# A change to a kernel

A Trainium2 kernel in Tile for eight cores. Each change is traced through the code before it is run; then its result is given, and at the end why.

## The inputs

From the reference program:

~~~python
kernel_name = 'mk_adj_resnorm_d4_adj_256_89f9fb'
~~~

The reference program's inputs, by name, type and shape, before any split over the cores:

~~~text
x: bfloat16 [16, 1024, 256]
adj: bfloat16 [16, 1024, 1024]
L0_gnn_W_q: bfloat16 [256, 256]
L0_gnn_W_k: bfloat16 [256, 256]
L0_gnn_W_v: bfloat16 [256, 256]
L0_gnn_W_e: bfloat16 [8, 1]
L0_gnn_W_o: bfloat16 [256, 256]
L1_gnn_gamma: bfloat16 [256]
L1_gnn_beta: bfloat16 [256]
L1_gnn_W_self: bfloat16 [256, 256]
L1_gnn_W_neigh: bfloat16 [256, 256]
L2_gnn_W_rel: bfloat16 [256, 256]
L2_gnn_b_rel: bfloat16 [256]
L2_gnn_W_root: bfloat16 [256, 256]
L2_gnn_ln_gamma: bfloat16 [256]
L2_gnn_ln_beta: bfloat16 [256]
L3_gnn_eps: bfloat16 [1]
L3_gnn_W1: bfloat16 [256, 512]
L3_gnn_b1: bfloat16 [512]
L3_gnn_W2: bfloat16 [512, 256]
L3_gnn_b2: bfloat16 [256]
~~~

## The kernel

This version passes the check below.

~~~python
from collections import deque
from contextlib import ExitStack
import concourse.bass as bass
from concourse import mybir
from concourse.masks import make_identity
from concourse.replica_groups import get_cc_xor_peer_info
BF = mybir.dt.bfloat16
F32 = mybir.dt.float32
I32 = mybir.dt.int32
ACT = mybir.ActivationFunctionType
ALU = mybir.AluOpType
PSUM = bass.MemoryType.PSUM
BIG = 1e30
EPS = 1e-5
NB, T, D, H, HD = 2, 8, 256, 8, 32
IB = 256
DVE_HEADS = ((), ())
def input_shard_spec():
    ax = ("core_a", "core_b", "hbm")
    return {"x": (ax, None, None), "adj": (ax, None, None)}
def kernel(tc, ins, outs):
    with ExitStack() as es:
        _body(tc, tc.nc, ins, outs, es)
def _body(tc, nc, ins, outs, es):
    nc.scalar.preload_act_table_set("natural_log_exp_and_others")
    const = es.enter_context(tc.tile_pool(name="const", bufs=1))
    sb = es.enter_context(tc.tile_pool(name="sb", bufs=2))
    small = es.enter_context(tc.tile_pool(name="small", bufs=4))
    ps_ = es.enter_context(tc.tile_pool(name="ps", bufs=1, space=PSUM))
    def bank(shape, dt, tag="mm"):
        return ps_.tile(shape, dt, name=tag, tag=tag, bufs={"sc": 5, "mm": 3}[tag])
    xnat = [const.tile([128, T, D], BF, name=f"x0_{b}") for b in range(NB)]
    nat = {}
    def load_x(b):
        nc.sync.dma_start(out=xnat[b][:], in_=ins["x"][b].rearrange("(p t) f -> p t f", t=T))
    def load_adj(b, c):
        nat[b, c] = sb.tile([128, 2, 1024], BF, name="nat", tag="nat", bufs=3)
        nc.sync.dma_start(out=nat[b, c][:], in_=ins["adj"][b].rearrange("(p t) j -> p t j", t=T)[:, 2 * c : 2 * c + 2, :])
    def load_w(name, kt, cols, eng, temp=False):
        w = sb.tile([128, kt, cols], BF, name="P", tag="P", bufs=8) if temp else const.tile([128, kt, cols], BF, name="w_" + name)
        eng.dma_start(out=w[:], in_=ins[name].rearrange("(k p) o -> p k o", p=128))
        return w
    load_x(0)
    we_b = const.tile([128, H], BF, name="we_b")
    nc.scalar.dma_start(out=we_b[:], in_=ins["L0_gnn_W_e"].rearrange("h o -> (o h)").partition_broadcast(128))
    wk, wq = (load_w("L0_gnn_W_" + c, 2, D, nc.scalar, True) for c in "kq")
    load_adj(0, 0)
    wv = load_w("L0_gnn_W_v", 2, D, nc.scalar, True)
    load_adj(0, 1)
    wo = load_w("L0_gnn_W_o", 2, D, nc.sync, True)
    load_adj(0, 2)
    warm = sb.tile([128, 512], BF, name="P", tag="P", bufs=8)
    nc.gpsimd.memset(warm[:], 0.0)
    ident = const.tile([128, 128], BF, name="ident")
    make_identity(nc, ident[:])
    pow2 = const.tile([128, H], F32, name="pow2")
    for h in range(H):
        nc.gpsimd.memset(pow2[:, h : h + 1], float(1 << h))
    eps_t = const.tile([128, 1], F32, name="eps_t")
    nc.gpsimd.memset(eps_t[:], EPS)
    vx = [const.tile([128, T, H, HD + 1], BF, name=f"vx{b}") for b in range(NB)]
    for b in range(NB):
        nc.gpsimd.memset(vx[b][:, :, :, HD : HD + 1], 1.0)
    wef = const.tile([128, H], F32, name="wef")
    neg = const.tile([128, H], F32, name="neg")
    sgn = const.tile([128, H], F32, name="sgn")
    mask = const.tile([128, 1], F32, name="mask")
    maski = const.tile([128, 1], I32, name="maski")
    diag = const.tile([128, H, 128], BF, name="diag")
    def edge_weights():
        nc.vector.tensor_copy(out=wef[:], in_=we_b[:])
        nc.vector.tensor_scalar(out=neg[:], in0=wef[:], scalar1=0.0, scalar2=None, op0=ALU.is_lt)
        nc.vector.tensor_scalar(out=sgn[:], in0=neg[:], scalar1=-2.0, scalar2=1.0, op0=ALU.mult, op1=ALU.add)
        nc.vector.tensor_tensor(out=neg[:], in0=neg[:], in1=pow2[:], op=ALU.mult)
        nc.vector.reduce_sum(out=mask[:], in_=neg[:], axis=mybir.AxisListType.X)
        nc.vector.tensor_copy(out=maski[:], in_=mask[:])
        nc.vector.tensor_tensor(out=wef[:], in0=wef[:], in1=sgn[:], op=ALU.mult)
        nc.vector.tensor_scalar(out=wef[:], in0=wef[:], scalar1=1e-20, scalar2=None, op0=ALU.max)
        nc.vector.tensor_tensor(out=wef[:], in0=wef[:], in1=sgn[:], op=ALU.mult)
        for h in range(H):
            nc.vector.tensor_scalar(out=diag[:, h, :], in0=ident[:], scalar1=wef[:, h : h + 1], scalar2=None, op0=ALU.mult)
    def signs(eng, heads):
        v = eng.value_load(maski[0:1, 0:1], min_val=0, max_val=255)
        return {h: eng.snap((v >> h) & 1, min_val=0, max_val=1) for h in heads}
    wT = {}
    def w_transpose(nm, w, eng, tag="sc"):
        ps = bank([128, 2, D], BF, tag)
        for kt in range(2):
            for ot in range(2):
                nc.tensor.transpose(ps[:, kt, ot * 128 : (ot + 1) * 128], w[:, ot, kt * 128 : (kt + 1) * 128], ident[:])
        wT[nm] = const.tile([128, 2, D], BF, name=f"wT{nm}")
        eng(out=wT[nm][:], in_=ps[:])
    adjT = [const.tile([128, T, 1024], BF, name=f"adjT{b}") for b in range(NB)]
    qT = [const.tile([128, 2, 1024], BF, name=f"qT{b}") for b in range(NB)]
    kT = [const.tile([128, 2, 1024], BF, name=f"kT{b}") for b in range(NB)]
    s_in = [const.tile([128, T], F32, name=f"s_in{b}") for b in range(NB)]
    s_out = [const.tile([128, T], F32, name=f"s_out{b}") for b in range(NB)]
    apn = {}
    for b in range(NB):
        nc.gpsimd.memset(s_out[b][:], 0.0)
    xT = [None] * NB
    def cp(e, out, in_):
        (nc.scalar.copy if e == "A" else nc.vector.tensor_copy)(out=out, in_=in_)
    def x_transpose(b, tag, e):
        xT[b] = sb.tile([128, 2, 1024], BF, name="xT", tag="xT", bufs=1)
        for f in range(2):
            ps = bank([128, 1024], BF, tag)
            for t in range(T):
                nc.tensor.transpose(ps[:, t * 128 : (t + 1) * 128], xnat[b][:, t, f * 128 : (f + 1) * 128], ident[:])
            cp(e[f], xT[b][:, f, :], ps[:])
    def proj(b, nm, hg, ih, tag, e):
        dst = (qT if nm == "q" else kT)[b]
        ps = bank([128, 512], F32, tag)
        sl = slice(ih * 512, (ih + 1) * 512)
        for k in range(2):
            nc.tensor.matmul(ps[:], wT[nm][:, k, hg * 128 : (hg + 1) * 128], xT[b][:, k, sl], start=(k == 0), stop=(k == 1))
        if nm == "k":
            cp(e, dst[:, hg, sl], ps[:])
        elif e == "A":
            nc.scalar.mul(out=dst[:, hg, sl], in_=ps[:], mul=HD**-0.5)
        else:
            nc.vector.tensor_scalar(out=dst[:, hg, sl], in0=ps[:], scalar1=HD**-0.5, scalar2=None, op0=ALU.mult)
    def vproj(b, j2, tag, e):
        ps = bank([128, 2, D], F32, tag)
        for u in range(2):
            for k in range(2):
                jt = j2 * 2 + u
                nc.tensor.matmul(ps[:, u, :], xT[b][:, k, jt * 128 : (jt + 1) * 128], wT["v"][:, k, :], start=(k == 0), stop=(k == 1))
        cp(e, vx[b][:, j2 * 2 : j2 * 2 + 2, :, 0:HD], ps[:].rearrange("p u (h d) -> p u h d", d=HD))
    def adj_T(b, c, u, tag, e):
        ps = bank([128, T, 128], BF, tag)
        for tj in range(T):
            nc.tensor.transpose(ps[:, tj, :], nat[b, c][:, u, bass.DynSlice(tj, 128, T)], ident[:])
        t = 2 * c + u
        cp(e, adjT[b][:, :, t * 128 : (t + 1) * 128], ps[:])
    def adj_mask(b, c, u, pool_an):
        if u == 0:
            apn[b, c] = sb.tile([128, 2, T, IB], BF, name="apn", tag="apn", bufs=2)
        src = adjT[b][:, :, (2 * c + u) * 128 : (2 * c + u + 1) * 128]
        us = slice(u * 128, (u + 1) * 128)
        m = sb.tile([128, T, 128], BF, name="msk", tag="msk", bufs=2)
        nc.vector.tensor_scalar(out=m[:], in0=src, scalar1=0.0, scalar2=-BIG, op0=ALU.is_equal, op1=ALU.mult)
        nc.vector.tensor_tensor(out=apn[b, c][:, 0, :, us], in0=src, in1=m[:], op=ALU.add)
        (nc.gpsimd if pool_an else nc.vector).tensor_tensor(out=apn[b, c][:, 1, :, us], in0=src, in1=m[:], op=ALU.subtract)
    def pool_sum(dst, src, n, length):
        t = sb.tile([128, 1024], F32, name="tree", tag="tree", bufs=1)
        v = t[:, 0 : n * length // 2].rearrange("p (n l) -> p n l", n=n)
        half = length // 2
        nc.gpsimd.tensor_tensor(out=v, in0=src[:, :, 0:half], in1=src[:, :, half:length], op=ALU.add)
        while half > 2:
            half //= 2
            nc.gpsimd.tensor_tensor(out=v[:, :, 0:half], in0=v[:, :, 0:half], in1=v[:, :, half : 2 * half], op=ALU.add)
        nc.gpsimd.tensor_tensor(out=dst, in0=v[:, :, 0], in1=v[:, :, 1], op=ALU.add)
    def degrees(b, c):
        pool_sum(s_in[b][:, 2 * c : 2 * c + 2], nat[b, c][:], 2, 1024)
        z = small.tile([128, T], F32, name="dg", tag="dg")
        pool_sum(z[:], adjT[b][:, :, c * 256 : (c + 1) * 256], T, 256)
        nc.gpsimd.tensor_tensor(out=s_out[b][:], in0=z[:], in1=s_out[b][:], op=ALU.add)
    def inv_sqrt(dst, sg, n):
        z = small.tile([128, n], F32, name="z", tag=f"z{n}")
        nc.vector.tensor_scalar(out=z[:], in0=dst, scalar1=0.0, scalar2=None, op0=ALU.is_equal)
        nc.vector.tensor_tensor(out=dst, in0=dst, in1=z[:], op=ALU.add)
        nc.vector.tensor_scalar(out=z[:], in0=z[:], scalar1=-sg, scalar2=sg, op0=ALU.mult, op1=ALU.add)
        yield
        nc.scalar.activation(out=dst, in_=dst, func=ACT.Ln)
        nc.scalar.activation(out=dst, in_=dst, func=ACT.Exp, scale=-0.5)
        yield
        nc.vector.tensor_tensor(out=dst, in0=dst, in1=z[:], op=ALU.mult)
    att = {}
    rs = [const.tile([128, 4, 2, 2, 4], F32, name=f"rs{b}") for b in range(NB)]
    def attention(b):
        pend = deque()
        def av(n):
            while len(pend) > n:
                ib, hg, jp, r, p, acc = pend.popleft()
                for u in range(2):
                    for it in range(2):
                        first = jp == 0 and u == 0 and r == 0 and it == 0
                        last = jp == 3 and u == 1 and r == 3 and it == 1
                        if first:
                            acc.append(bank([128, 2, 4, HD + 1], F32, "mm"))
                        nc.tensor.matmul(acc[0][:, it, r, :], p[:, u, it * 128 : (it + 1) * 128], vx[b][:, jp * 2 + u, hg * 4 + r, :],
                                         start=first, stop=last, skip_group_check=True)
                if jp == 3 and r == 3:
                    w = rs[b][:, ib, hg, :, :]
                    nc.vector.reciprocal(out=w, in_=acc[0][:, :, :, HD])
                    nc.vector.tensor_tensor(out=att[b, ib][:, :, hg * 128 : (hg + 1) * 128].rearrange("p t (h d) -> p t h d", d=HD),
                                            in0=acc[0][:, :, :, 0:HD], in1=w.unsqueeze(3).to_broadcast([128, 2, 4, HD]), op=ALU.mult)
        for ib in range(4):
            isl = slice(ib * IB, (ib + 1) * IB)
            att[b, ib] = sb.tile([128, 2, D], BF, name="att", tag="att", bufs=3)
            for hg in range(2):
                acc = []
                for jp in range(4):
                    j0 = jp * 2
                    lag = len(pend)
                    sc = [None] * 4
                    def bias(r, sel):
                        return apn[b, ib][:, bass.ds(sel[hg * 4 + r], 1), j0 : j0 + 2, :].rearrange("p o j i -> p (o j) i")
                    for r in range(4):
                        sc[r] = bank([128, 2, IB], F32, "sc")
                        if r not in DVE_HEADS[b]:
                            nc.tensor.matmul(sc[r][:], diag[:, hg * 4 + r, :], bias(r, sel_pe), start=True, stop=False, skip_group_check=True)
                        if r < 3:
                            lag -= 1
                            av(max(lag, 2))
                    for u in range(2):
                        for r in range(4):
                            nc.tensor.matmul(sc[r][:, u, :], kT[b][32 * r : 32 * r + 32, hg, (j0 + u) * 128 : (j0 + u + 1) * 128],
                                             qT[b][32 * r : 32 * r + 32, hg, isl], start=(u == 0 and r in DVE_HEADS[b]), stop=(u == 1),
                                             tile_position=(32 * r, 0), skip_group_check=True)
                    av(2)
                    for r in range(4):
                        h = hg * 4 + r
                        if r in DVE_HEADS[b]:
                            nc.vector.scalar_tensor_tensor(out=sc[r][:], in0=bias(r, sel_dve), scalar=wef[:, h : h + 1], in1=sc[r][:], op0=ALU.mult, op1=ALU.add)
                    for r in range(4):
                        p = sb.tile([128, 2, IB], BF, name="P", tag="P", bufs=8)
                        nc.scalar.activation(out=p[:], in_=sc[r][:], func=ACT.Exp)
                        pend.append((ib, hg, jp, r, p, acc))
                    yield
        av(0)
        yield
    def ln(y, xo, xh=None):
        n = 2 if xh is None else 4
        st = small.tile([128, 2, 6], F32, name="st", tag="st")
        mv = small.tile([128, 2, 2], F32, name="mv", tag="mv")
        ve = small.tile([128, 4], F32, name="ve", tag="ve")
        nmr = small.tile([128, 2], F32, name="nmr", tag="nmr")
        for u in range(2):
            nc.vector.bn_stats(out=st[:, u, :], in_=y[:, u, :])
            nc.vector.bn_aggr(out=mv[:, u, :], in_=st[:, u, :])
        nc.vector.tensor_scalar(out=ve[:, 0:2], in0=mv[:, :, 1], scalar1=EPS, scalar2=None, op0=ALU.add)
        if xh is not None:
            nc.vector.reciprocal(out=ve[:, 2:4], in_=ve[:, 0:2])
            nc.vector.tensor_tensor(out=ve[:, 2:4], in0=ve[:, 2:4], in1=mv[:, :, 1], op=ALU.mult)
            nc.vector.tensor_scalar(out=ve[:, 2:4], in0=ve[:, 2:4], scalar1=EPS, scalar2=None, op0=ALU.add)
        yield
        nc.scalar.activation(out=ve[:, 0:n], in_=ve[:, 0:n], func=ACT.Ln)
        nc.scalar.activation(out=ve[:, 0:n], in_=ve[:, 0:n], func=ACT.Exp, scale=-0.5)
        yield
        nc.vector.scalar_tensor_tensor(out=nmr[:], in0=mv[:, :, 0], scalar=-1.0, in1=ve[:, 0:2], op0=ALU.mult, op1=ALU.mult)
        for u in range(2):
            nc.vector.tensor_scalar(out=xo[:, u, :], in0=y[:, u, :], scalar1=ve[:, u : u + 1], scalar2=nmr[:, u : u + 1], op0=ALU.mult, op1=ALU.add)
        if xh is not None:
            for u in range(2):
                nc.vector.tensor_scalar(out=xh[:, u, :], in0=xo[:, u, :], scalar1=ve[:, 2 + u : 3 + u], scalar2=None, op0=ALU.mult)
    class Lazy(dict):
        def __init__(self, tag, shape, bufs):
            self.tag, self.shape, self.bufs = tag, shape, bufs
        def __missing__(self, b):
            self[b] = sb.tile(self.shape, BF, name=self.tag, tag=self.tag, bufs=self.bufs)
            return self[b]
    xs = Lazy("xs", [128, T, D], 2)
    hT = Lazy("hT", [128, 2, 1024], 2)
    us = [Lazy("us", [128, T, D], 3) for _ in range(2)]
    W = {}
    done = set()
    chains = []
    def start(ch):
        next(ch)
        chains.append(ch)
    def tsl(c):
        return slice(2 * c, 2 * c + 2)
    def new(tag, dt, bufs):
        return sb.tile([128, 2, D], dt, name=tag, tag=tag, bufs=bufs)
    def to_T(b, c, src, g, be, e):
        ps = bank([128, 2, 256], BF)
        for f in range(2):
            for u in range(2):
                nc.tensor.transpose(ps[:, f, u * 128 : (u + 1) * 128], src[:, u, f * 128 : (f + 1) * 128], ident[:])
        for f in range(2):
            dst = hT[b][:, f, c * 256 : (c + 1) * 256]
            if e == "A":
                nc.scalar.activation(out=dst, in_=ps[:, f, :], func=ACT.Identity, scale=g[:, f : f + 1], bias=be[:, f : f + 1])
            else:
                nc.vector.tensor_scalar(out=dst, in0=ps[:, f, :], scalar1=g[:, f : f + 1], scalar2=be[:, f : f + 1], op0=ALU.mult, op1=ALU.add)
    def weight_mm(ps, b, c, w, start=True, stop=True):
        for u in range(2):
            t = 2 * c + u
            for k in range(2):
                nc.tensor.matmul(ps[:, u, :], hT[b][:, k, t * 128 : (t + 1) * 128], w[:, k, :], start=start and k == 0, stop=stop and k == 1)
    def post(b, c):
        ps = bank([128, 2, 256], BF)
        for f in range(2):
            for u in range(2):
                nc.tensor.transpose(ps[:, f, u * 128 : (u + 1) * 128], att[b, c][:, u, f * 128 : (f + 1) * 128], ident[:])
        aT = sb.tile([128, 2, 256], BF, name="aT", tag="aT")
        nc.vector.tensor_copy(out=aT[:], in_=ps[:])
        isq = inv_sqrt(s_in[b][:, 2 * c : 2 * c + 2], 1.0, 2)
        next(isq)
        yield -0.3
        ps = bank([128, 2, D], F32)
        for u in range(2):
            for k in range(2):
                nc.tensor.matmul(ps[:, u, :], aT[:, k, u * 128 : (u + 1) * 128], wT["o"][:, k, :], start=(k == 0), stop=(k == 1))
        y, xh = new("y", F32, 3), new("xh", BF, 3)
        nc.vector.tensor_tensor(out=y[:], in0=ps[:], in1=xnat[b][:, tsl(c), :], op=ALU.add)
        next(isq)
        l = ln(y, xs[b][:, tsl(c), :], xh)
        next(l)
        yield -0.55
        yield -0.01
        next(l)
        next(isq, None)
        yield -0.05
        next(l, None)
        yield -0.05
        to_T(b, c, xh, W["g1"], W["be1"], "D")
        yield -0.3
        ps = bank([128, 2, D], F32)
        weight_mm(ps, b, c, W["wn"])
        for u in range(2):
            t = 2 * c + u
            nc.vector.tensor_scalar(out=us[0][b][:, t, :], in0=ps[:, u, :], scalar1=s_in[b][:, t : t + 1], scalar2=None, op0=ALU.mult)
        done.add(("post", b, c))
        yield -0.55
    def chain1(b, c, ps, w):
        for u in range(2):
            t = 2 * c + u
            nc.vector.scalar_tensor_tensor(out=w[:, u, :], in0=ps[:, u, :], scalar=s_out[b][:, t : t + 1], in1=w[:, u, :], op0=ALU.mult, op1=ALU.add)
        yield
        yield
        a = new("a", F32, 2)
        nc.scalar.activation(out=a[:], in_=w[:], func=ACT.Abs)
        nc.scalar.activation(out=a[:], in_=a[:], func=ACT.Exp, scale=-1.0)
        nc.scalar.activation(out=a[:], in_=a[:], func=ACT.Ln, bias=1.0)
        nc.vector.scalar_tensor_tensor(out=w[:], in0=w[:], scalar=0.0, in1=xs[b][:, tsl(c), :], op0=ALU.max, op1=ALU.add)
        yield
        y, xh = new("y", F32, 3), new("xh", BF, 3)
        nc.vector.tensor_tensor(out=y[:], in0=w[:], in1=a[:], op=ALU.add)
        l = ln(y, xs[b][:, tsl(c), :], xh)
        next(l)
        yield
        yield
        next(l)
        yield
        next(l, None)
        yield
        to_T(b, c, xh, W["g2"], W["be2"], "A")
        yield
        ps = bank([128, 2, D], F32)
        weight_mm(ps, b, c, W["wrel"])
        nc.scalar.copy(out=us[1][b][:, tsl(c), :], in_=ps[:])
        done.add(("l1", b, c))
    def chain2(b, c, ps):
        y, xx = new("y", F32, 3), new("xx", BF, 2)
        nc.vector.tensor_scalar(out=xx[:], in0=xs[b][:, tsl(c), :], scalar1=2.0, scalar2=None, op0=ALU.mult)
        nc.vector.scalar_tensor_tensor(out=y[:], in0=ps[:], scalar=0.0, in1=xx[:], op0=ALU.max, op1=ALU.add)
        l = ln(y, xs[b][:, tsl(c), :])
        next(l)
        yield
        yield
        next(l)
        yield
        next(l, None)
        done.add(("l2", b, c))
    def chain3(b, c, ps):
        y = new("y", F32, 3)
        nc.vector.tensor_tensor(out=y[:], in0=ps[:], in1=xs[b][:, tsl(c), :], op=ALU.add)
        l = ln(y, xs[b][:, tsl(c), :])
        next(l)
        yield
        yield
        next(l)
        yield
        next(l, None)
        done.add(("l3", b, c))
        gather(b, c)
    def all_done(*key):
        return all(key + (c,) in done for c in range(4))
    def layers(b):
        while not all_done("post", b):
            yield 0
        isq = inv_sqrt(s_out[b][:], -1.0, T)
        next(isq)
        yield -0.05
        next(isq)
        yield -0.05
        next(isq, None)
        for c in range(4):
            w = new("w", F32, 4)
            ps = bank([128, 2, D], F32)
            weight_mm(ps, b, c, W["wsum"])
            nc.scalar.copy(out=w[:], in_=ps[:])
            yield 0.55
            ps = bank([128, 2, D], F32)
            for u in range(2):
                t = 2 * c + u
                for jt in range(T):
                    nc.tensor.matmul(ps[:, u, :], adjT[b][:, jt, t * 128 : (t + 1) * 128], us[0][b][:, jt, :], start=(jt == 0), stop=(jt == T - 1))
                if u == 1:
                    start(chain1(b, c, ps, w))
                yield 1.05
        while not all_done("l1", b):
            yield 0
        for c in range(4):
            ps = bank([128, 2, D], F32)
            for u in range(2):
                t = 2 * c + u
                nc.tensor.matmul(ps[:, u, :], one_row[:], W["brel"][:], start=True, stop=False)
                for k in range(2):
                    nc.tensor.matmul(ps[:, u, :], hT[b][:, k, t * 128 : (t + 1) * 128], W["wroot"][:, k, :], start=False, stop=False)
                for jt in range(T):
                    nc.tensor.matmul(ps[:, u, :], adjT[b][:, jt, t * 128 : (t + 1) * 128], us[1][b][:, jt, :], start=False, stop=(jt == T - 1))
                if u == 1:
                    start(chain2(b, c, ps))
                yield 1.45
        while not (all_done("l2", b) and (b == 0 or all_done("l3", 0))):
            yield 0
        x3 = xs[b]
        h3 = sb.tile([128, 2, 1024], BF, name="h3", tag="xT", bufs=1)
        hid = {}
        def agg(ih, f):
            ps = bank([128, 512], F32)
            for jt in range(T):
                nc.tensor.matmul(ps[:], x3[:, jt, f * 128 : (f + 1) * 128], adjT[b][:, jt, ih * 512 : (ih + 1) * 512], start=(jt == 0), stop=False)
                if jt == 3:
                    yield 1.05
            for u in range(4):
                nc.tensor.matmul(ps[:, u * 128 : (u + 1) * 128], x3[:, ih * 4 + u, f * 128 : (f + 1) * 128], W["eident"][:], start=False, stop=(u == 3))
            cp("AD"[f], h3[:, f, ih * 512 : (ih + 1) * 512], ps[:])
            yield 1.35
        def hidden(ih, m):
            if m == 0:
                hid[ih] = sb.tile([128, 4, 512], BF, name="hid", tag="hid", bufs=1)
            isl = slice(ih * 512, (ih + 1) * 512)
            ps = bank([128, 512], F32)
            for k in range(2):
                nc.tensor.matmul(ps[:], W["w1"][:, k, m * 128 : (m + 1) * 128], h3[:, k, isl], start=(k == 0), stop=(k == 1))
            if m % 2 == 0:
                nc.scalar.activation(out=hid[ih][:, m, :], in_=ps[:], func=ACT.Relu, bias=W["b1"][:, m : m + 1])
            else:
                nc.vector.tensor_scalar(out=hid[ih][:, m, :], in0=ps[:], scalar1=W["b1"][:, m : m + 1], scalar2=0.0, op0=ALU.add, op1=ALU.max)
        def final(c):
            ps = bank([128, 2, D], F32)
            for u in range(2):
                nc.tensor.matmul(ps[:, u, :], one_row[:], W["b2"][:], start=True, stop=False)
                for m in range(4):
                    nc.tensor.matmul(ps[:, u, :], hid[c // 2][:, m, ((2 * c + u) % 4) * 128 : ((2 * c + u) % 4 + 1) * 128], W["w2"][:, m, :], start=False, stop=(m == 3))
            start(chain3(b, c, ps))
        for args in ((0, 0), (0, 1), (1, 0)):
            yield from agg(*args)
        for m in range(4):
            hidden(0, m)
            yield 0.55
        yield from agg(1, 1)
        for c in range(2):
            final(c)
            yield 1.3
        for m in range(4):
            hidden(1, m)
            yield 0.55
        for c in range(2, 4):
            final(c)
            yield 1.3
    dst = outs[0].rearrange("(r b) (p t) f -> b r p t f", b=NB, t=T)
    land = nc.dram_tensor("land", [NB, 4, 8, 128, 2 * D], BF)
    E = mybir.EngineType
    cc = es.enter_context(tc.collective(replica_groups=[list(range(8))], shared_outs=[land[:]], sems=8))
    entered = []
    def gather(b, c):
        mine = xs[b][:, tsl(c), :]
        recv = cc.sems[4 * b + c]
        for arm in tc.SwitchCoreId([E.Pool, E.SP], n=128):
            rank = arm.logical % 8
            if rank:
                to = get_cc_xor_peer_info(arm.logical, rank)
                cc.remote_dma(land[b, c, rank], mine.rearrange("p t f -> p (t f)"), remote_sem=recv, pid=to.peer_pid, routing_id=to.peer_routing_id, dma_engine_mask=to.peer_dma_mask)
            else:
                n = sum(bin(get_cc_xor_peer_info(arm.logical + r, r).peer_dma_mask).count("1") for r in range(1, 8))
                nc.sync.dma_start(out=dst[b][0, :, tsl(c), :], in_=mine)
                if not entered:
                    cc.wait_entry_barrier(synchronizes=[land[:]])
                cc.wait_inc(recv, n, acquire=[land[b, c]])
                nc.sync.dma_start(out=dst[b][1:8, :, tsl(c), :], in_=land[b, c, 1:8].rearrange("r p (t f) -> r p t f", f=D))
        entered.append(1)
    one_row = const.tile([128, 128], BF, name="one_row")
    def load_rest():
        load_x(1)
        W["wn"], W["ws"] = load_w("L1_gnn_W_neigh", 2, D, nc.gpsimd), load_w("L1_gnn_W_self", 2, D, nc.gpsimd)
        def load_vec(name, kt):
            v = const.tile([128, kt], BF, name="v_" + name)
            nc.gpsimd.dma_start(out=v[:], in_=ins[name].rearrange("(k p) -> p k", p=128))
            vf = const.tile([128, kt], F32, name="vf_" + name)
            nc.gpsimd.tensor_copy(out=vf[:], in_=v[:])
            return vf
        W["g1"], W["be1"] = load_vec("L1_gnn_gamma", 2), load_vec("L1_gnn_beta", 2)
        W["wsum"] = const.tile([128, 2, D], BF, name="wsum")
        nc.gpsimd.tensor_tensor(out=W["wsum"][:], in0=W["ws"][:], in1=W["wn"][:], op=ALU.add)
        W["wrel"], W["wroot"] = load_w("L2_gnn_W_rel", 2, D, nc.gpsimd), load_w("L2_gnn_W_root", 2, D, nc.gpsimd)
        W["w1"], W["w2"] = load_w("L3_gnn_W1", 2, 512, nc.gpsimd), load_w("L3_gnn_W2", 4, D, nc.gpsimd)
        W["g2"], W["be2"] = load_vec("L2_gnn_ln_gamma", 2), load_vec("L2_gnn_ln_beta", 2)
        W["b1"] = load_vec("L3_gnn_b1", 4)
        for key, name in (("b2", "L3_gnn_b2"), ("brel", "L2_gnn_b_rel")):
            W[key] = const.tile([128, D], BF, name=key)
            nc.gpsimd.memset(W[key][:], 0.0)
            nc.gpsimd.dma_start(out=W[key][0:1, :], in_=ins[name][:].unsqueeze(0))
        nc.gpsimd.memset(one_row[:], 0.0)
        nc.gpsimd.memset(one_row[0:1, :], 1.0)
        epsb = const.tile([128, 1], BF, name="epsb")
        nc.gpsimd.dma_start(out=epsb[:], in_=ins["L3_gnn_eps"][:].partition_broadcast(128))
        eps1 = const.tile([128, 1], F32, name="eps1")
        nc.gpsimd.tensor_scalar(out=eps1[:], in0=epsb[:], scalar1=1.0, scalar2=None, op0=ALU.add)
        W["eident"] = const.tile([128, 128], BF, name="eident")
        nc.gpsimd.tensor_scalar(out=W["eident"][:], in0=ident[:], scalar1=eps1[:], scalar2=None, op0=ALU.mult)
    E = mybir.EngineType
    order = ExitStack()
    order.enter_context(tc.manual_schedule(engines={E.PE, E.Activation, E.DVE, E.Pool}))
    for _ in range(11):
        ps = bank([128, 512], F32, "mm")
        nc.tensor.matmul(ps[:], warm[:, 0:128], warm[:], start=True, stop=True)
    edge_weights()
    x_transpose(0, "sc", "DA")
    w_transpose("k", wk, nc.scalar.copy)
    w_transpose("q", wq, nc.vector.tensor_copy)
    proj(0, "k", 0, 0, "sc", "A")
    proj(0, "q", 0, 0, "sc", "D")
    for u in range(2):
        adj_T(0, 0, u, "sc", "A")
        adj_mask(0, 0, u, False)
    proj(0, "k", 0, 1, "sc", "A")
    w_transpose("v", wv, nc.scalar.copy)
    sel_pe = signs(nc.tensor, range(H))
    dve_h = set(DVE_HEADS[0]) | set(DVE_HEADS[1])
    sel_dve = signs(nc.vector, [h for h in range(H) if h % 4 in dve_h])
    vproj(0, 0, "mm", "A")
    vproj(0, 1, "mm", "A")
    proj(0, "q", 1, 0, "mm", "D")
    proj(0, "k", 1, 0, "mm", "A")
    vproj(0, 2, "mm", "A")
    vproj(0, 3, "mm", "D")
    proj(0, "k", 1, 1, "mm", "D")
    degrees(0, 0)
    load_rest()
    load_adj(0, 3)
    def after(step, gen):
        while state["step"] < step:
            yield 0
        yield from gen
    def unit(cost, fn, *a):
        fn(*a)
        yield cost
    def prep_chunk(b, c):
        for u in range(2):
            adj_T(b, c, u, "mm", "D")
            yield 0.55
            adj_mask(b, c, u, False)
            if u:
                degrees(b, c)
                n = 4 * b + c + 3
                if n < 8:
                    load_adj(n // 4, n % 4)
            yield 0.05
    def rest0():
        yield from unit(0.55, proj, 0, "q", 0, 1, "mm", "D")
        yield from unit(0.55, proj, 0, "q", 1, 1, "mm", "D")
        yield from unit(0.3, w_transpose, "o", wo, nc.vector.tensor_copy, "mm")
    def prep_x1():
        yield from unit(1.05, x_transpose, 1, "mm", "DD")
        for nm in "kq":
            for hg in range(2):
                for ih in range(2):
                    yield from unit(0.55, proj, 1, nm, hg, ih, "mm", "D")
        for j2 in range(4):
            yield from unit(0.55, vproj, 1, j2, "mm", "D")
    state = {"step": 0}
    tasks = [after(8 * (4 * b + c - 1), prep_chunk(b, c)) for b in range(NB) for c in range(4) if b + c] + [rest0()]
    tasks += [after(8 * (4 * b + c + 1) + 2, post(b, c)) for b in range(NB) for c in range(4)]
    tasks += [after(6, prep_x1()), layers(0)]
    def tick(budget):
        for ch in list(chains):
            if next(ch, "end") == "end":
                chains.remove(ch)
        left = budget
        for t in list(tasks):
            while left > 0:
                c = next(t, None)
                if c is None:
                    tasks.remove(t)
                    break
                left -= abs(c)
                if c <= 0:
                    break
        return left
    credit = 0.0
    for b in range(NB):
        for g, _ in enumerate(attention(b)):
            state["step"] = 32 * b + min(g + 1, 32)
            credit = min(credit + (0.7, 1.3)[b], 1.6)
            credit = tick(credit)
    state["step"] = 100
    order.close()
    with tc.manual_schedule(engines={E.PE}):
        tasks.insert(0, layers(1))
        while tasks or chains:
            tick(0.5)
~~~

## The check

Each version is built for the chip and then run in the instruction-level simulator with its race detector on. The run must end, and the outputs must be finite and agree with the reference within bounds. A version can fail by a data race, a semaphore race, a deadlock, NaN or inf, wrong values, a read of memory that it has not written, or a refusal by the build. The simulator fills memory that was never written with NaN and refuses most reads of bytes that still belong to an earlier tile. Tile gives a tile its slot at its first write; tiles of one tag take their slots in the order in which the code first writes them, while other ready work may be reordered; a deadlock over slots is found when the kernel is built. The race detector takes semaphore waits and drains, with what follows from them, as order. Queue order serves between TensorE's matmuls and transposes, except in the row-tile case below; on another engine it does not order a compute instruction's write after an earlier compute instruction's read, whatever the distance. It also counts as data races, when nothing orders them, two engines on one PSUM bank and 32-partition quadrant, reads included; two matmuls from different row tiles of one tiling mode into one bank and quadrant; and two Pool instructions in which different Q7 cores both read or both write the same 16 partitions, the cores being counted from each operand's start partition. A wait on an engine's compute instruction covers its earlier compute instructions. Most reads of SBUF or PSUM bytes last written under another tensor's name are refused, padding included.

## Change 1, to the kernel above

~~~diff
--- before.py
+++ after.py
@@ -12,6 +12,7 @@
 PSUM = bass.MemoryType.PSUM
 BIG = 1e30
 EPS = 1e-5
+SAFE = 1e25
 NB, T, D, H, HD = 2, 8, 256, 8, 32
 IB = 256
 DVE_HEADS = ((), ())
@@ -27,7 +28,13 @@
     sb = es.enter_context(tc.tile_pool(name="sb", bufs=2))
     small = es.enter_context(tc.tile_pool(name="small", bufs=4))
     ps_ = es.enter_context(tc.tile_pool(name="ps", bufs=1, space=PSUM))
+    aside = []
+    def slot(tag, bufs):
+        own = {"y": "as", "xh": "ap", "aT": "ap"}.get(tag, tag + "_b")
+        return {"tag": own, "bufs": 1} if aside else {"tag": tag, "bufs": bufs}
     def bank(shape, dt, tag="mm"):
+        if aside:
+            tag = "sc"
         return ps_.tile(shape, dt, name=tag, tag=tag, bufs={"sc": 5, "mm": 3}[tag])
     xnat = [const.tile([128, T, D], BF, name=f"x0_{b}") for b in range(NB)]
     nat = {}
@@ -167,6 +174,9 @@
         yield
         nc.vector.tensor_tensor(out=dst, in0=dst, in1=z[:], op=ALU.mult)
     att = {}
+    ones = const.tile([128, 1], BF, name="ones")
+    nc.gpsimd.memset(ones[:], 1.0)
+    flag = [const.tile([1, 1], I32, name=f"flag{b}") for b in range(NB)]
     rs = [const.tile([128, 4, 2, 2, 4], F32, name=f"rs{b}") for b in range(NB)]
     def attention(b):
         pend = deque()
@@ -223,10 +233,10 @@
         yield
     def ln(y, xo, xh=None):
         n = 2 if xh is None else 4
-        st = small.tile([128, 2, 6], F32, name="st", tag="st")
-        mv = small.tile([128, 2, 2], F32, name="mv", tag="mv")
-        ve = small.tile([128, 4], F32, name="ve", tag="ve")
-        nmr = small.tile([128, 2], F32, name="nmr", tag="nmr")
+        st = small.tile([128, 2, 6], F32, name="st", **slot("st", 4))
+        mv = small.tile([128, 2, 2], F32, name="mv", **slot("mv", 4))
+        ve = small.tile([128, 4], F32, name="ve", **slot("ve", 4))
+        nmr = small.tile([128, 2], F32, name="nmr", **slot("nmr", 4))
         for u in range(2):
             nc.vector.bn_stats(out=st[:, u, :], in_=y[:, u, :])
             nc.vector.bn_aggr(out=mv[:, u, :], in_=st[:, u, :])
@@ -263,7 +273,7 @@
     def tsl(c):
         return slice(2 * c, 2 * c + 2)
     def new(tag, dt, bufs):
-        return sb.tile([128, 2, D], dt, name=tag, tag=tag, bufs=bufs)
+        return sb.tile([128, 2, D], dt, name=tag, **slot(tag, bufs))
     def to_T(b, c, src, g, be, e):
         ps = bank([128, 2, 256], BF)
         for f in range(2):
@@ -280,14 +290,14 @@
             t = 2 * c + u
             for k in range(2):
                 nc.tensor.matmul(ps[:, u, :], hT[b][:, k, t * 128 : (t + 1) * 128], w[:, k, :], start=start and k == 0, stop=stop and k == 1)
-    def post(b, c):
+    def post(b, c, again=False):
         ps = bank([128, 2, 256], BF)
         for f in range(2):
             for u in range(2):
                 nc.tensor.transpose(ps[:, f, u * 128 : (u + 1) * 128], att[b, c][:, u, f * 128 : (f + 1) * 128], ident[:])
-        aT = sb.tile([128, 2, 256], BF, name="aT", tag="aT")
+        aT = sb.tile([128, 2, 256], BF, name="aT", **slot("aT", 2))
         nc.vector.tensor_copy(out=aT[:], in_=ps[:])
-        isq = inv_sqrt(s_in[b][:, 2 * c : 2 * c + 2], 1.0, 2)
+        isq = iter((1, 2)) if again else inv_sqrt(s_in[b][:, 2 * c : 2 * c + 2], 1.0, 2)
         next(isq)
         yield -0.3
         ps = bank([128, 2, D], F32)
@@ -315,6 +325,64 @@
             nc.vector.tensor_scalar(out=us[0][b][:, t, :], in0=ps[:, u, :], scalar1=s_in[b][:, t : t + 1], scalar2=None, op0=ALU.mult)
         done.add(("post", b, c))
         yield -0.55
+    def out_of_range(b):
+        ok = small.tile([128, 64], F32, name="ok", tag="ok", bufs=1)
+        cnt = small.tile([128, 1], F32, name="cnt", tag="cnt", bufs=1)
+        cntb = small.tile([128, 1], BF, name="cntb", tag="cntb", bufs=1)
+        r = rs[b][:].rearrange("p a b c d -> p (a b c d)")
+        nc.vector.tensor_scalar(out=ok[:], in0=r, scalar1=1.0 / SAFE, scalar2=None, op0=ALU.is_ge)
+        nc.vector.scalar_tensor_tensor(out=ok[:], in0=r, scalar=SAFE, in1=ok[:], op0=ALU.is_le, op1=ALU.mult)
+        nc.vector.reduce_sum(out=cnt[:], in_=ok[:], axis=mybir.AxisListType.X)
+        nc.vector.tensor_copy(out=cntb[:], in_=cnt[:])
+        ps = bank([128, 1], F32)
+        nc.tensor.matmul(ps[0:1, :], cntb[:], ones[:], start=True, stop=True)
+        nc.vector.tensor_scalar(out=flag[b][:], in0=ps[0:1, :], scalar1=128.0 * 64 - 0.5, scalar2=None, op0=ALU.is_lt)
+    def exact_attention(b, c):
+        att[b, c] = new("att", BF, 1)
+        for u in range(2):
+            t = 2 * c + u
+            an = sb.tile([128, 1024], BF, name="an", tag="an", bufs=1)
+            nc.sync.dma_start(out=an[:], in_=ins["adj"][b].rearrange("(p t) j -> p t j", t=T)[:, t, :])
+            av = an[:].rearrange("p (q j) -> p j q", j=T)
+            m = sb.tile([128, T, 128], BF, name="am", tag="am", bufs=1)
+            nc.vector.tensor_scalar(out=m[:], in0=av, scalar1=0.0, scalar2=-BIG, op0=ALU.is_equal, op1=ALU.mult)
+            for h in range(H):
+                hg, r = h // 4, h % 4
+                sc = sb.tile([128, T, 128], F32, name="as", tag="as", bufs=1)
+                for jh in range(2):
+                    ps = bank([128, 4, 128], F32, "sc")
+                    nc.tensor.matmul(ps[:], qT[b][32 * r : 32 * r + 32, hg, t * 128 : (t + 1) * 128], kT[b][32 * r : 32 * r + 32, hg, jh * 512 : (jh + 1) * 512],
+                                     start=True, stop=True, tile_position=(32 * r, 0))
+                    sl = slice(4 * jh, 4 * jh + 4)
+                    nc.vector.scalar_tensor_tensor(out=sc[:, sl, :], in0=av[:, sl, :], scalar=wef[:, h : h + 1], in1=ps[:], op0=ALU.mult, op1=ALU.add)
+                nc.vector.tensor_tensor(out=sc[:], in0=sc[:], in1=m[:], op=ALU.add)
+                mx = small.tile([128, 2], F32, name="mx", tag="mx")
+                nc.vector.reduce_max(out=mx[:, 0:1], in_=sc[:].rearrange("p a b -> p (a b)"), axis=mybir.AxisListType.X)
+                nc.vector.tensor_scalar(out=mx[:, 0:1], in0=mx[:, 0:1], scalar1=-1.0, scalar2=None, op0=ALU.mult)
+                p = sb.tile([128, T, 128], BF, name="ap", tag="ap", bufs=1)
+                nc.scalar.activation(out=p[:], in_=sc[:], func=ACT.Exp, bias=mx[:, 0:1], accum_out=mx[:, 1:2])
+                nc.vector.reciprocal(out=mx[:, 1:2], in_=mx[:, 1:2])
+                ps = bank([128, T, 128], BF, "sc")
+                for jt in range(T):
+                    nc.tensor.transpose(ps[:, jt, :], p[:, jt, :], ident[:])
+                pT = sb.tile([128, T, 128], BF, name="apT", tag="apT", bufs=1)
+                nc.vector.tensor_copy(out=pT[:], in_=ps[:])
+                ps = bank([128, HD], F32, "sc")
+                for jt in range(T):
+                    nc.tensor.matmul(ps[:], pT[:, jt, :], vx[b][:, jt, h, 0:HD], start=(jt == 0), stop=(jt == T - 1))
+                nc.vector.tensor_scalar(out=att[b, c][:, u, h * HD : (h + 1) * HD], in0=ps[:], scalar1=mx[:, 1:2], scalar2=None, op0=ALU.mult)
+    def guard(b):
+        out_of_range(b)
+        for _ in range(3):
+            yield -0.05
+        bad = nc.values_load(flag[b][0:1, 0:1], min_val=0, max_val=1)
+        with tc.If(bad > 0):
+            aside.append(1)
+            for c in range(4):
+                exact_attention(b, c)
+                for _ in post(b, c, True):
+                    pass
+            aside.pop()
     def chain1(b, c, ps, w):
         for u in range(2):
             t = 2 * c + u
@@ -372,6 +440,7 @@
     def layers(b):
         while not all_done("post", b):
             yield 0
+        yield from guard(b)
         isq = inv_sqrt(s_out[b][:], -1.0, T)
         next(isq)
         yield -0.05
~~~

### Trace

1. The diff, in order.
 - `SAFE = 1e25` is a new constant.
 - `aside`/`slot`: while `aside` is non-empty, work tiles take one-buffer tags (`as`, `ap`, or the name with `_b`), and `bank` is forced to tag `sc`.
 - `ones` [128,1] BF and `flag0`/`flag1` [1,1] I32 join `const`.
 - `ln`, `new` and `aT` take their tag through `slot`.
 - `post` gains `again`, which replaces the `inv_sqrt` generator with `iter((1, 2))`.
 - `out_of_range` adds `ok`, `cnt`, `cntb`, one `mm` bank and DVE and PE work.
 - `exact_attention` adds tags `an`, `am`, `as`, `ap`, `apT`, `att_b`, `mx` and `sc` banks.
 - `guard` adds `values_load` and a `tc.If`.
 - `layers` runs `guard(b)` after all posts of batch b.

2. Space, in bytes per partition with 32-byte padding.
 - Old `const`: xnat 8192, vx 8448, diag 2048, wT 4096, adjT 32768, qT+kT 16384, the permanent weights 9216 (wn, ws, wsum, wrel, wroot, w1, w2), brel+b2 1024, ident+eident+one_row 768, rs 512, small vectors 768. That is 84224; `ones` and the flags add 96, giving 84320.
 - Old `sb`: nat 12288, P 8192, xT 4096, apn 16384, msk 4096, tree 4096, att 3072, xs 8192, hT 8192, us 12288, aT 2048, y 6144, xh 3072, w 8192, a 4096, xx 2048, hid 4096 = 110592.
 - New `sb`: an 2048, am 2048, as 4096, ap 2048, apT 2048, att_b 1024 = 13312, giving 123904.
 - `small`: 1024 old, plus ok 256, cnt and cntb 64, mx 128, st_b 64, three others 96 = 1632.
 - Total 209856. The Trainium skill's SBUF page gives 224 KiB less 16 KiB of descriptor scratch, about 208 KiB = 212992. About 3 KiB remain, so it fits, narrowly. PSUM stays at 5 + 3 banks.

3. Is `rs[b]` fully written before `out_of_range` reads it? The view `"p a b c d -> p (a b c d)"` has 4·2·2·4 = 64 columns, and `ok` is [128,64]. Each (ib, hg) writes 8 columns by `nc.vector.reciprocal(out=w, ...)`, over 8 pairs. `guard(0)` follows `all_done("post", 0)`; post(0,3) is gated at step 34, after `av(0)` of attention(0). post(1,3) waits for step 66, which only `state["step"] = 100` reaches. All 64 columns are written by then.

4. The count: `ok` is 1 where rs >= 1e-25 and rs <= 1e25. `reduce_sum` gives at most 64 in F32, exact in BF16. The matmul has lhsT `cntb` [128,1] and rhs `ones` [128,1], so its output is [1,1], matching `ps[0:1, :]`. The sum 8192 is exact in fp32; `is_lt` 8191.5 gives 0, or 1 otherwise. The output is int32 in SBUF, from one PSUM input. `ones` is written by a Pool memset under its own name. The range 0..1 matches `min_val=0, max_val=1`. All operands are legal.

5. Can the `mm` bank of `out_of_range` starve? At guard(0), attention(1) may hold one open `acc`; post keeps no `ps` across a yield (each is evacuated before the next one); layers(0) itself holds none yet. That leaves two slots. At guard(1), attention is over and layers(0) may hold one across a yield. Again slots are free.

6. Do the `sc` banks inside the If wait on something that comes after it? Attention yields only after all four `nc.scalar.activation(out=p[:], in_=sc[r][:], ...)` are emitted, so every `sc` tile has its last reader before the tick that opens the If. The open `acc` is in `mm`, untouched inside since `bank` forces `sc`. No wait runs forwards.

7. One-buffer tags inside the If.
 - `as`: score tile for h, last read by its Exp, then h+1; after sixteen heads `y` takes the slot, and its last reader is `ln`'s `xo` write. The next `as` is written in the next c.
 - `ap`: p is read by eight transposes; `aT` is next, read by the `wT["o"]` matmuls; then `xh`, read by the `to_T` transposes. aT's last reader is emitted before xh's first write.
 - `apT`, `an`, `am`, `att_b`: each old tile's last reader precedes the next tile's first write in program order.
 - `st_b`, `mv_b`, `ve_b`, `nmr_b`: one `ln` per `post`.
 The loop `for _ in post(b, c, True): pass` runs to its end, so no generator is interleaved. No slot cycle exists.

8. `iter((1, 2))`: `next(isq)` gives 1, the second gives 2, and `next(isq, None)` gives None, with no StopIteration. `s_in` is not inverted twice, as it should not be. The repeat rewrites `xs[b]`, `hT[b]` and `us[0][b]`, tiles the first post already created by `Lazy`; so no outside tile first appears inside a skipped branch. `att[b, c]` is rebound in Python, but after guard(b) nothing reads `att` for that batch.

9. Is the untaken path complete? The first post has written `xs`, `hT` and `us[0]`, so layers read valid data whether or not the branch runs. Tiles written only inside the If are read only inside it. The If holds no collective and no `cc.sems` wait; its only DMA is the `an` load on SP. Tile generates the semaphores for it.

10. Would the branch's arithmetic hold if taken? `an` rows are p·T+t; `"p (q j) -> p j q"` places token q·T+jt at [jt, q], which is the column order jt·128+q of `kT`. The score is adj·wef + qk, then -1e30 where adj is 0, less the row maximum. `pT[:, jt, :]` has keys on partitions, matching `vx[b][:, jt, h, 0:HD]`. Banks: [128,4,128] F32 = 2048 bytes, [128,8,128] BF = 2048 bytes. The K=32 matmuls of head r use row tile 32r at operands starting at 32r; a different row tile reuses a bank only after the ScalarE or DVE read that frees the slot. All DVE pairs start at partition 0.

11. Will it be taken? `rs` would have to leave 1e±25, i.e. a log-sum beyond about ±57. The passing version takes exp without subtracting a maximum, which stays finite and accurate up to 88; the input scale is not printed. Either way step 10 finds the result right.

12. Do three extra yields upset the schedule? `yield -0.05` costs little and delays layers(0) by three ticks. `us` has three slots: us[0][0], us[1][0], us[0][1] in some order; us[1][1] waits on layers(0)'s readers, which do not depend on layers(1)'s later work. `h3` in tag `xT` still follows prep_x1. No new cycle.

13. How `tc.If` and `values_load` behave inside `manual_schedule`, and how many registers remain beside the eight of `sel_pe`, is not in the printed lines. Nothing printed shows a conflict; one flag value per guard is a small load.

14. Weighing: no fault was found. The riskiest access is the reuse of `sc` banks inside the If in the middle of attention(1); it is closed by the Exp reads emitted before `yield`. The residual risks are the 3 KiB margin and the If in a manual schedule. The forecast is a pass.

Verdict before the run: it passes the check (chance of passing: 78 in 100).

### Result

The version passed the check.

## Why change 1 passed

A near version deadlocked:

~~~text
concourse.bass_interp.DeadlockException: Deadlock detected!
Tile mm_3457 (needed by I-2887, BassTileConditionalBlock from kernel.py::373) is waiting for a slot of tag 'mm' (without tag= or offset=, a tile's tag is its name) of pool 'ps' (bufs=3); only 1 of that tag's slots is held (by mm_2732), but this control-flow block can't start until as many are free as its body uses.
If the tiles on a line above must be live at the same time, raise bufs= for their tag or give some of them another tag.
Core 0, ins I-5357, InstTensorScalarPtr from kernel.py::162 deadlocked waiting for instruction I-2887, BassTileConditionalBlock from kernel.py::373 to start in instruction I-5357
[cut]
~~~

From that version to this one (the hunks that bear on the fault; 4 others are left out):

~~~diff
--- before.py
+++ after.py
@@ -29,5 +29,11 @@
     small = es.enter_context(tc.tile_pool(name="small", bufs=4))
     ps_ = es.enter_context(tc.tile_pool(name="ps", bufs=1, space=PSUM))
+    aside = []
+    def slot(tag, bufs):
+        own = {"y": "as", "xh": "ap", "aT": "ap"}.get(tag, tag + "_b")
+        return {"tag": own, "bufs": 1} if aside else {"tag": tag, "bufs": bufs}
     def bank(shape, dt, tag="mm"):
+        if aside:
+            tag = "sc"
         return ps_.tile(shape, dt, name=tag, tag=tag, bufs={"sc": 5, "mm": 3}[tag])
     xnat = [const.tile([128, T, D], BF, name=f"x0_{b}") for b in range(NB)]
@@ -372,8 +378,10 @@
         bad = nc.values_load(flag[b][0:1, 0:1], min_val=0, max_val=1)
         with tc.If(bad > 0):
+            aside.append(1)
             for c in range(4):
                 exact_attention(b, c)
                 for _ in post(b, c, True):
                     pass
+            aside.pop()
     def chain1(b, c, ps, w):
         for u in range(2):
~~~

The rule comes from the message: a control-flow block "can't start until as many are free as its body uses". The risky place is `with tc.If(bad > 0):`, emitted by `guard(0)` while `attention(1)` is still under way.

In the near version, `post` inside the block took its banks from `mm`, which has three slots. The build stopped with "only 1 of that tag's slots is held (by mm_2732)", so two free slots were not enough. The holder is likely the open accumulator `acc` of `attention(1)`: at a `yield`, `pend` still keeps entries whose matmuls, and the reciprocal and multiply that read the bank, are emitted only later. Under `tc.manual_schedule` those come behind the block, and the block waits for the slot they free. I-5357, a DVE instruction, waits in turn for the block to start.

Here `aside.append(1)` makes `bank` execute `tag = "sc"`, so the body uses no `mm` slot and `acc` may stay open. The five `sc` slots can all become free: every `sc[r]` has its last reader, `nc.scalar.activation(out=p[:], in_=sc[r][:], func=ACT.Exp)`, emitted before `attention` yields, and later filler work uses `mm`. `aside.pop()` restores `mm` after the block.

On a chip. No chip run of this version is shown, and a pass in the simulator leaves that open.

The trace in hindsight. The forecast was right. Step 6 decided it: the Exp reads of `sc` are emitted before the tick that opens the If, and the open `acc` in `mm` is untouched inside. It did not state the builder's rule, as the message puts it, that a block "can't start until as many are free as its body uses"; the near run's message supplies that. The 209856-byte sum recounts correctly, and the build settles the narrow margin. The pass also settles step 13's doubt over `tc.If` and `values_load` in a manual schedule, which rested on unseen builder behaviour. Step 11 left open whether the branch is taken, because the input scale is not printed; the pass does not show which path ran.

To carry over. When a `tc.If` is added amid a hand-ordered schedule, count for each tag the slots that the new tiles of its body use, and check that as many are free or held by tiles whose last reader is emitted before the block. Free slots for one tile at a time are not enough.
